# A change to a kernel

A Trainium2 kernel in raw Bass. Each change is traced through the code before it is run; then its result is given, and at the end why.

## The inputs

From the reference program:

~~~python
kernel_name = 'mk_metaformer_d4_conv_nchw256_r4_b13ede'
~~~

The reference program's inputs, by name, type and shape:

~~~text
x: float32 [4, 64, 16, 16]
L0_conv_fc_w: float32 [64, 64]
L0_conv_fc_b: float32 [64]
L0_conv_dist_w: float32 [16, 64]
L0_conv_bn_gamma: float32 [64]
L0_conv_bn_beta: float32 [64]
L0_ffn_router_w: float32 [8, 64]
L0_ffn_w1: float32 [8, 682, 64]
L0_ffn_w2: float32 [8, 64, 682]
L0_ffn_w3: float32 [8, 682, 64]
L1_conv_Wq: float32 [64, 64]
L1_conv_Wk: float32 [16, 64]
L1_conv_Wv: float32 [16, 64]
L1_conv_gamma_q: float32 [64]
L1_conv_beta_q: float32 [64]
L1_conv_gamma_v: float32 [16]
L1_conv_beta_v: float32 [16]
L1_conv_pos_w: float32 [16, 1, 7, 7]
L1_conv_pos_b: float32 [16]
L1_ffn_Wr: float32 [64, 8]
L1_ffn_br: float32 [8]
L1_ffn_W1: float32 [8, 64, 128]
L1_ffn_b1: float32 [8, 128]
L1_ffn_W2: float32 [8, 128, 64]
L1_ffn_b2: float32 [8, 64]
L1_ffn_gamma: float32 [64]
L1_ffn_beta: float32 [64]
L2_conv_w_qkv: float32 [384, 64, 3, 3]
L2_conv_head_scale: float32 [8]
L2_conv_w_out: float32 [64, 128, 1, 1]
L2_conv_gamma: float32 [64]
L2_conv_beta: float32 [64]
L2_ffn_gate_w: float32 [64, 8]
L2_ffn_gate_b: float32 [8]
L2_ffn_w1: float32 [8, 64, 256]
L2_ffn_b1: float32 [8, 256]
L2_ffn_w2: float32 [8, 256, 64]
L2_ffn_b2: float32 [8, 64]
L3_conv_w_l: float32 [32, 64, 3, 3]
L3_conv_s_l: float32 [32]
L3_conv_o_l: float32 [32]
L3_conv_w_r: float32 [32, 64, 3, 3]
L3_conv_s_r: float32 [32]
L3_conv_o_r: float32 [32]
L3_conv_w_t: float32 [32, 64, 3, 3]
L3_conv_s_t: float32 [32]
L3_conv_o_t: float32 [32]
L3_conv_w_b: float32 [32, 64, 3, 3]
L3_conv_s_b: float32 [32]
L3_conv_o_b: float32 [32]
L3_conv_w2: float32 [64, 32, 3, 3]
L3_conv_s2: float32 [64]
L3_conv_o2: float32 [64]
L3_conv_w1: float32 [64, 64, 1, 1]
L3_conv_s1: float32 [64]
L3_conv_o1: float32 [64]
L3_ffn_W_gat: float32 [64, 16]
L3_ffn_att_src: float32 [4, 4]
L3_ffn_att_dst: float32 [4, 4]
L3_ffn_b_gat: float32 [16]
L3_ffn_ln_gamma: float32 [16]
L3_ffn_ln_beta: float32 [16]
L3_ffn_W1: float32 [4, 64, 128]
L3_ffn_b1: float32 [4, 128]
L3_ffn_W2: float32 [4, 128, 64]
L3_ffn_b2: float32 [4, 64]
L3_ffn_edge_index: int32 [2, 262144]
~~~

## The kernel

This version passes the check below. Parts that the changes do not touch are left out, as marked.

~~~python
from contextlib import ExitStack
import numpy as np
import concourse.bass as bass
from concourse import mybir
F32 = mybir.dt.float32
F32R = mybir.dt.float32r
F16 = mybir.dt.float16
I32 = mybir.dt.int32
ALU = mybir.AluOpType
ACT = mybir.ActivationFunctionType
AX = mybir.AxisListType
P = 128
# ... lines 13 to 15 left out
T = B * N
NB = T // P
HALF = 512
# ... lines 19 to 36 left out
        sb = lambda name, shape: ctx.enter_context(nc.sbuf_tensor(name, shape, F32))
# ... lines 38 to 46 left out
        self.PS = ctx.enter_context(nc.psum_tensor("PS", [P, 8, HALF], F32))
# ... lines 48 to 60 left out
    do = lambda ins: m.dve_step(v, ins)
# ... lines 62 to 75 left out
def norm_scalar(a, m, padded=None):
# ... lines 77 to 82 left out
    if padded is not None:
        a.wait_ge(m.sem("padded_zero"), m.pads + 1)
        for low in range(2):
            for b in range(B):
                src = m.PS[0:C, b // 2, (b % 2) * N:(b % 2 + 1) * N].rearrange("c (h w) -> c h w", h=HH)
                a.copy(padded[low * C:(low + 1) * C, b, 1 - low:1 - low + HH, 1:1 + WW], src).then_inc(m.sem("norm_pad"), 1)
# ... lines 89 to 92 left out
        last = t.transpose(m.PS[0:C, j // 4, (j % 4) * P:(j % 4 + 1) * P], m.Xn[:, j, :], m.ident[:])
# ... lines 94 to 114 left out
def batch_stats_vector(v, m, rows, src, stats, agg, eps, gamma, beta, scale, shift, tag):
    do = lambda ins: m.dve_step(v, ins)
# ... lines 117 to 122 left out
    do(v.tensor_tensor(scale, gamma, agg[0:rows, 4:5], ALU.mult))
    do(v.tensor_tensor(agg[0:rows, 5:6], agg[0:rows, 0:1], scale, ALU.mult))
    v.tensor_tensor(shift, beta, agg[0:rows, 5:6], ALU.subtract).then_inc(m.sem(tag + "_affine"), 1)
# ... lines 126 to 130 left out
    do = lambda ins: m.dve_step(v, ins)
# ... lines 132 to 138 left out
def softmax_scalar(a, m, p, tag, k):
    a.wait_ge(m.sem(tag + "_less_max"), k)
    a.activation(p, p, ACT.Exp).then_inc(m.sem(tag + "_exp"), 1)
SENTINEL = -1.0e30
def top_mask_vector(v, m, p16, top8, marked, blocks, choices, keep, wide):
    do = lambda ins: m.dve_step(v, ins)
# ... lines 145 to 149 left out
        do(v.match_replace(out=marked[:, b, 0:wide + 8 - keep], in_to_replace=top8[:, b, :],
                           in_values=p16[:, b, 0:wide + 8 - keep], imm_value=-2 * BIG))
# ... lines 152 to 156 left out
        block = ctx.enter_context(nc.Block())
        @block.sync
        def _(sp):
            sp.dma_start(m.ident[:], w["ident"]).then_inc(loaded, 16)
            sp.dma_start(xc[:].rearrange("c (b n) -> c b n", b=B), w["x"]).then_inc(loaded, 16)
            sp.dma_start(m.XT[C:C + 1, :], w["ones"]).then_inc(loaded, 16)
            sp.wait_ge(loaded, 48)
        @block.tensor
        def _(t):
            t.wait_ge(loaded, 48)
            for j in range(NB):
                last = t.transpose(m.PS[:, 0, j * C:(j + 1) * C], xc[:, j * P:(j + 1) * P], m.ident[0:C, 0:C])
            last.then_inc(m.sem("x_turned"), 1)
        @block.vector
        def _(v):
            v.wait_ge(m.sem("x_turned"), 1)
            m.dve_step(v, v.tensor_copy(m.X[:], m.PS[:, 0, :].rearrange("p (n c) -> p n c", n=NB)))
# ... lines 174 to 176 left out
        block = ctx.enter_context(nc.Block())
        @block.tensor
        def _(t):
            for j in range(NB):
                last = t.transpose(m.PS[0:C, j // 4, (j % 4) * P:(j % 4 + 1) * P], m.X[:, j, :], m.ident[:])
            last.then_inc(m.sem("out_turned"), 1)
        @block.vector
        def _(v):
            v.wait_ge(m.sem("out_turned"), 1)
            v.tensor_copy(xc[:].rearrange("c (k f) -> c k f", k=2), m.PS[0:C, 0:2, :]).then_inc(m.sem("out_ready"), 1)
        @block.sync
        def _(sp):
            sp.wait_ge(m.sem("out_ready"), 1)
            sp.dma_start(out, xc[:].rearrange("c (b n) -> c b n", b=B)).then_inc(m.sem("stored"), 16)
            sp.wait_ge(m.sem("stored"), 16)
# ... lines 192 to 194 left out
def l0_conv_stage(nc, m, w):
    k = m.norms + 1
    with ExitStack() as ctx:
        sb = lambda name, shape: ctx.enter_context(nc.sbuf_tensor("l0c_" + name, shape, F32))
# ... lines 199 to 210 left out
        S = lambda name: m.sem("l0c_" + name)
        block = ctx.enter_context(nc.Block())
        @block.sync
        def _(sp):
            sp.dma_start(dist_w[:], w["l0_dist_w"]).then_inc(S("w"), 16)
            sp.dma_start(fc_w[:], w["l0_fc_w"]).then_inc(S("w"), 16)
            sp.dma_start(bn[:], w["l0_bn"]).then_inc(S("w"), 16)
            sp.wait_ge(S("w"), 48)
        @block.gpsimd
        def _(g):
            for k, buf in enumerate((left, right)):
                if k:
                    g.wait_ge(S("minus"), 2 * k)
                g.memset(buf[:], 0.0).then_inc(S("minus"), 1)
                g.wait_ge(S("minus"), 2 * k + 1)
                at = 64 if buf is left else 32
                g.memset(buf[at:at + EMB, :], -1.0).then_inc(S("minus"), 1)
        @block.scalar
        def _(a):
            norm_scalar(a, m)
            a.wait_ge(S("emb"), 1)
            for h in range(2):
                half = slice(h * HALF, (h + 1) * HALF)
                if h == 0:
                    a.wait_ge(S("minus"), 4)
                a.copy(right[0:EMB, half], m.PS[0:EMB, 2 + h, :]).then_inc(S("rows"), 1)
                a.mul(left[0:EMB, half], m.PS[0:EMB, 2 + h, :], 2.0).then_inc(S("rows"), 1)
                a.activation(left[32:32 + EMB, half], m.PS[0:EMB, 2 + h, :], ACT.Square).then_inc(S("rows"), 1)
                a.activation(right[64:64 + EMB, half], m.PS[0:EMB, 2 + h, :], ACT.Square).then_inc(S("rows"), 1)
# ... lines 240 to 246 left out
            for h in range(2):
                part = slice(h * HALF, (h + 1) * HALF)
                a.activation(lo[:, part], m.PS[0:C, h, :], ACT.Identity, bias=aff[:, 1:2], scale=aff[:, 0:1]).then_inc(S("act"), 1)
                a.activation(sig[:, part], m.PS[0:C, h, :], ACT.Sigmoid, bias=aff[:, 1:2], scale=aff[:, 0:1]).then_inc(S("act"), 1)
# ... lines 251 to 357 left out
def l0_ffn_stage(nc, m, w):
    with ExitStack() as ctx:
        sb = lambda name, shape, dt=F32: ctx.enter_context(nc.sbuf_tensor("l0f_" + name, shape, dt))
# ... lines 361 to 373 left out
        S = lambda name: m.sem("l0f_" + name)
# ... lines 375 to 377 left out
        block = ctx.enter_context(nc.Block())
# ... lines 379 to 386 left out
        def _(sp):
            sp.dma_start(rw[:], w["l0_rw"]).then_inc(S("w"), 16)
            sp.dma_start(sel[:], w["sel16"]).then_inc(S("w"), 16)
            for s in range(2):
                load(sp, s, s)
                load2(sp, s, s)
            with sp.Fori(0, E0 // 2 - 1) as i:
                for s in range(2):
                    sp.wait_ge(S("split"), 2 * i + (s + 1))
                    load(sp, 2 * i + (2 + s), s)
                    sp.wait_ge(S("slot_free"), 2 * i + (s + 3))
                    load2(sp, 2 * i + (2 + s), s)
# ... lines 399 to 405 left out
        def _(g):
            g.memset(zeros[:], 0.0).then_inc(S("zeros"), 1)
            g.wait_ge(S("zeros"), 1)
            for s in range(2):
                split(g, 0, s)
            for e in range(1, E0, 2):
                g.wait_ge(*((S("split"), 2) if e == 1 else (S("xgs_lo_odd"), e // 2)))
                g.wait_ge(S("xgs_hi"), e + 1)
                g.tensor_tensor(xgs[C:2 * C, e, :], xg[:, e % 4, :], xgs[0:C, e, :], ALU.subtract).then_inc(S("xgs_lo_odd"), 1)
            g.wait_ge(S("xgs_lo_odd"), E0 // 2)
            with g.Fori(0, E0 // 2 - 1) as i:
                for s in range(2):
                    split(g, i + 1, s)
        @block.tensor
        def _(t):
# ... lines 421 to 442 left out
            with t.Fori(0, E0 // 2) as i:
                def up(q):
# ... lines 445 to 450 left out
                    half = slice(h * HALF, (h + 1) * HALF)
                    for z in range(2):
                        x = xs[:, half] if z == 0 else xgs[:, bass.ds(2 * i + s, 1), half].rearrange("c e n -> c (e n)")
                        for part in (hi, lo):
                            last = t.matmul(m.PS[0:k, 2 + 2 * (q % RING0) + z, :], part[s][:, z, at:at + k], x, start=(part is hi), stop=(part is lo))
# ... lines 456 to 477 left out
        def _(a):
            norm_scalar(a, m)
            a.wait_ge(m.sem("norm_xt"), 2 * m.norms + 2)
            a.copy(xs[0:C, :], m.XT[0:C, :]).then_inc(S("xs"), 1)
            softmax_scalar(a, m, prob[:, :, 0:E0], "l0f", 1)
            a.wait_ge(S("w"), 32)
            a.copy(pick[:], sel[:]).then_inc(S("pick"), 1)
            a.wait_ge(S("gate_turned"), 1)
            a.copy(gateT[:].rearrange("e (k f) -> e k f", k=2), m.PS[0:2 * E0, 6:8, :]).then_inc(S("gateT"), 1)
            for e in range(E0):
                a.wait_ge(S("xg"), 2 * e + 2)
                a.copy(xgs[0:C, e, :], xg[:, e % 4, :]).then_inc(S("xgs_hi"), 1)
            with a.Fori(0, E0 // 2) as i:
                for q, (s, j, h) in enumerate(steps):
                    k = HT[j][1]
                    a.wait_ge(S("up"), n * i + (q + 1))
                    if q >= RING0:
                        a.wait_ge(S("hid"), n * i + (q - RING0 + 1))
                    a.activation(silu[0:k, q % RING0, :], m.PS[0:k, 2 + 2 * (q % RING0), :], ACT.Silu).then_inc(S("silu"), 1)
        @block.vector
        def _(v):
# ... lines 499 to 518 left out
            for e in range(E0):
# ... lines 520 to 522 left out
                for h in range(2):
                    half = slice(h * HALF, (h + 1) * HALF)
                    v.tensor_tensor(xg[:, e % 4, half], m.PS[0:C, 2 + 2 * (e % 2) + h, :], m.XT[0:C, half], ALU.mult).then_inc(S("xg"), 1)
                if e % 2:
                    low_half(e - 1)
            with v.Fori(0, E0 // 2) as i:
# ... lines 529 to 542 left out
def l1_conv_stage(nc, m, w):
    with ExitStack() as ctx:
        sb = lambda name, shape, dt=F32: ctx.enter_context(nc.sbuf_tensor("l1c_" + name, shape, dt))
# ... lines 546 to 561 left out
        S = lambda name: m.sem("l1c_" + name)
        rows_of = lambda j: VD if j == 0 else P
        bank = lambda j: 2 + 2 * (j % 3)
        block = ctx.enter_context(nc.Block())
        @block.sync
        def _(sp):
            for k in range(2):
                half = slice(k * C, (k + 1) * C)
                sp.dma_start(raw7[half], w["l1_wv7"]).then_inc(S("raw7"), 16)
                sp.dma_start(raw[half, 0:2, :], w["l1_wv"]).then_inc(S("raw"), 16)
                sp.dma_start(raw[half, 2:6, :], w["l1_wq"]).then_inc(S("raw"), 16)
                sp.dma_start(raw[half, 6, :], w["l1_wk"]).then_inc(S("raw"), 16)
            for dst, src in ((bn6[:, 0:2, :], "l1_bnv"), (bn6[:, 2:6, :], "l1_bnq"), (bn7[:, 0, :], "l1_bnv7")):
                sp.dma_start(dst, w[src]).then_inc(S("bn"), 16)
            for dst, src in ((pos_w, "l1_pos_w"), (pos_b, "l1_pos_b"), (pick, "l1_pick")):
                sp.dma_start(dst[:], w[src]).then_inc(S("w"), 16)
            sp.wait_ge(S("vimg"), B)
            for r in range(R1):
                sp.dma_start(vrow[r * VD:(r + 1) * VD], vimg[:, :, r:r + HH, :]).then_inc(S("vrow"), 16)
        @block.gpsimd
        def _(g):
            g.memset(zeros[:], 0.0).then_inc(S("zeros"), 1)
            g.wait_ge(S("zeros"), 1)
            g.memset(vimg[:], 0.0).then_inc(S("vzero"), 1)
            g.wait_ge(S("vzero"), 1)
            g.wait_ge(S("raw7"), 32)
            parts = [(raw7[:], hi7[:], lo7[:])] + [(raw[:, at:to, :], hi[:, at:to, :], lo[:, at:to, :]) for at, to in ((0, 2), (2, 7))]
            for k, (whole, high, low) in enumerate(parts):
                if k == 1:
                    g.wait_ge(S("raw"), 96)
                nothing = zeros[:, 0:1] if k == 0 else zeros[:, 0:1].unsqueeze(2)
                g.tensor_tensor(high, whole, nothing.broadcast_to(whole.shape), ALU.add).then_inc(S("hi"), 1)
                g.wait_ge(S("hi"), k + 1)
                g.tensor_tensor(low, whole, high, ALU.subtract).then_inc(S("split"), 1)
        @block.tensor
        def _(t):
            def project(dst_bank, rows, weights):
                for h in range(2):
                    for part in weights:
                        last = t.matmul(m.PS[0:rows, dst_bank + h, :], part, xs[:, h * HALF:(h + 1) * HALF],
                                        start=(part is weights[0]), stop=(part is weights[1]))
# ... lines 603 to 629 left out
        def _(a):
# ... lines 631 to 644 left out
            for b in range(B):
                img = m.PS[0:VD, bank(0) + b // 2, (b % 2) * N:(b % 2 + 1) * N].rearrange("c (h w) -> c h w", h=HH)
                ins = a.activation(vimg[:, b, PAD1:PAD1 + HH, PAD1:PAD1 + WW], img, ACT.Identity, bias=aff7[:, 0, 1:2], scale=aff7[:, 0, 0:1])
                ins.then_inc(S("vimg"), 1)
            a.wait_ge(S("vimg"), B)
            a.activation(junk[0:1, 0:1], m.ident[0:1, 0:1], ACT.Identity).then_inc(S("taken"), 1)
# ... lines 651 to 655 left out
            def normalise(j):
                a.activation(proj[:, j, :], proj[:, j, :], ACT.Identity, bias=aff6[:, j, 1:2], scale=aff6[:, j, 0:1]).then_inc(S("normed"), 1)
# ... lines 658 to 660 left out
            for b in range(B):
                img = slice(b * N, (b + 1) * N)
                a.activation(kk[:, img], m.PS[:, b // 2, (b % 2) * N:(b % 2 + 1) * N], ACT.Exp, bias=kmax[:, b:b + 1],
# ... lines 664 to 667 left out
            for g in range(2):
                a.wait_ge(S("pos"), g + 1)
                for b in range(B):
                    a.activation(lam[:, g, b * N:(b + 1) * N], m.PS[:, 2 + 2 * g + b // 2, (b % 2) * N:(b % 2 + 1) * N], ACT.Identity,
                                 bias=lc[:, g, b:b + 1]).then_inc(S("lam"), 1)
        @block.vector
        def _(v):
# ... lines 675 to 709 left out
            for g in range(2):
                for b in range(B):
                    img = slice(b * N, (b + 1) * N)
                    do(v.tensor_tensor_reduce(out=junk[:], in0=kk[:, img], in1=vv[:, g, img], scale=1.0, scalar=0.0,
# ... lines 714 to 730 left out
def l1_ffn_stage(nc, m, w):
    with ExitStack() as ctx:
        sb = lambda name, shape, dt=F32: ctx.enter_context(nc.sbuf_tensor("l1f_" + name, shape, dt))
# ... lines 734 to 744 left out
        cap, capm = sb("cap", [B, E1]), sb("capm", [B, E1])
# ... lines 746 to 751 left out
        S = lambda name: m.sem("l1f_" + name)
        nw = 8
        steps = [(h, e) for e in range(E1) for h in range(2)]
        block = ctx.enter_context(nc.Block())
        @block.sync
        def _(sp):
            for k in range(2):
                sp.dma_start(raw[k * C:(k + 1) * C, :, :], w["l1_w1"]).then_inc(S("raw"), 16)
            for dst, src in ((wr, "l1_wr"), (br, "l1_br"), (b1, "l1_b1"), (w2, "l1_w2"), (b2, "l1_b2"),
                             (lnw, "l1_ln"), (pickb, "pick4"), (ones, "ones4")):
                sp.dma_start(dst[:], w[src]).then_inc(S("w"), 16)
        @block.gpsimd
        def _(g):
            g.memset(zero[:], 0.0).then_inc(S("zero"), 1)
            g.memset(zeros[:], 0.0).then_inc(S("zeros"), 1)
            g.wait_ge(S("zeros"), 1)
            g.wait_ge(S("raw"), 32)
            for k in range(2):
                part = slice(k * E1 // 2, (k + 1) * E1 // 2)
                shape = [2 * C, E1 // 2, F1]
                g.tensor_tensor(hi[:, part, :], raw[:, part, :], zeros[:, 0:1].unsqueeze(2).broadcast_to(shape), ALU.add).then_inc(S("hi"), 1)
                g.wait_ge(S("hi"), k + 1)
                g.tensor_tensor(lo[:, part, :], raw[:, part, :], hi[:, part, :], ALU.subtract).then_inc(S("split"), 1)
        @block.tensor
        def _(t):
            def up(j):
# ... lines 778 to 781 left out
                for part in (hi, lo):
                    last = t.matmul(m.PS[:, 2 + j % 2, :], part[:, e, :], xs[:, h * HALF:(h + 1) * HALF], start=(part is hi), stop=(part is lo))
# ... lines 784 to 813 left out
        def _(a):
            def gelu(j):
                h, e = steps[j]
                a.wait_ge(S("up"), j + 1)
                a.activation(hid[:, j, :], m.PS[:, 2 + j % 2, :], ACT.Gelu, bias=b1[:, e:e + 1]).then_inc(S("hid"), 1)
# ... lines 819 to 824 left out
            a.activation(rt[:, 0, 0:E1], rt[:, 0, 0:E1], ACT.Exp).then_inc(S("top_exp"), 1)
# ... lines 826 to 832 left out
            for s in range(2):
                ins = a.activation(m.Y2[:, s * N:(s + 1) * N], m.PS[:, 0, s * N:(s + 1) * N], ACT.Identity, bias=b2g[:, s:s + 1])
# ... lines 835 to 838 left out
        def _(v):
# ... lines 840 to 850 left out
            v.tensor_copy(cap[:], rt[:, 0, 0:E1]).then_inc(S("soft"), 1)
            v.wait_ge(S("load"), 1)
            do(v.tensor_scalar(cap[:], m.PS[0:B, 4, 0:E1], float(T // B), None, ALU.mult))
            do(v.tensor_scalar(capm[:], cap[:], CAP1, None, ALU.is_gt))
            do(v.tensor_scalar(cap[:], cap[:], CAP1, None, ALU.max))
            do(v.reciprocal(cap[:], cap[:]))
            do(v.tensor_scalar(cap[:], cap[:], CAP1, -1.0, ALU.mult, ALU.add))
            do(v.tensor_tensor(cap[:], cap[:], capm[:], ALU.mult))
            do(v.scalar_tensor_tensor(out=rt[:, 0, 0:E1], in0=cap[:], scalar=1.0, in1=rt[:, 0, 0:E1], op0=ALU.add, op1=ALU.mult))
# ... lines 860 to 898 left out
def l2_conv_stage(nc, m, w):
    with ExitStack() as ctx:
        sb = lambda name, shape: ctx.enter_context(nc.sbuf_tensor("l2c_" + name, shape, F32))
        wqkv, wo, bn = sb("wqkv", [P, len(PAIRS), 3, P]), sb("wo", [P, 2, C]), sb("bn", [P, 2])
        hs, parity = sb("hs", [P, HEADS2]), sb("parity", [P, 2])
        head = sb("head", [P, HEADS2, P])
# ... lines 905 to 922 left out
        S = lambda name: m.sem("l2c_" + name)
# ... lines 924 to 926 left out
        block = ctx.enter_context(nc.Block())
        @block.sync
        def _(sp):
            for dst, src in ((hs, "l2_hs"), (dis, "dis"), (wqkv, "l2_wqkv"), (parity, "parity"), (head, "head"), (head8, "head8"),
                             (wo, "l2_wo"), (bn, "l2_bn")):
                sp.dma_start(dst[:], w[src]).then_inc(S("w"), 16)
        @block.tensor
        def _(t):
# ... lines 935 to 959 left out
            for g in range(HEADS2):
                for h in range(2):
# ... lines 962 to 964 left out
                    t.matmul(m.PS[:, u % 2, :], head[:, g, :], q2[:, h * HALF:(h + 1) * HALF], start=True, stop=True).then_inc(S("qn_ps"), 1)
# ... lines 966 to 968 left out
            with t.Fori(0, B // 2) as i:
# ... lines 970 to 1002 left out
        def _(a):
            norm_scalar(a, m, xp)
            a.wait_ge(S("w"), 16 * nw)
            a.activation(hs[:], hs[:], ACT.Exp, scale=-1.0).then_inc(S("minus_exp"), 1)
            a.wait_ge(S("far"), HEADS2)
            for g in range(HEADS2):
                a.activation(pb[:, g], far[:, g], ACT.Exp).then_inc(S("pb"), 1)
# ... lines 1010 to 1012 left out
            for z in range(2):
                a.activation(kz[:, z, :].rearrange("p (k f) -> p k f", k=2), m.PS[:, 2:4, :], ACT.Copy, scale=parity[:, z:z + 1]).then_inc(S("k_done"), 1)
# ... lines 1015 to 1017 left out
            a.activation(kn[:].rearrange("p z g -> p (z g)"), m.PS[:, 7, 0:NB * HEADS2], ACT.Sqrt, bias=smooth[:, 0:1]).then_inc(S("kn"), 1)
            for u in range(2 * HEADS2):
                a.wait_ge(S("qn_ps"), u + 1)
                a.activation(qn[:, u // 2, (u % 2) * HALF:(u % 2 + 1) * HALF], m.PS[:, u % 2, :], ACT.Sqrt, bias=smooth[:, 0:1]).then_inc(S("qn"), 1)
# ... lines 1022 to 1024 left out
            with a.Fori(0, B // 2) as i:
                def logs(u):
# ... lines 1027 to 1029 left out
                    for z in range(2):
                        a.activation(den[:, u % R, z * N:(z + 1) * N], qn[:, g, bass.ds((2 * i + s) * N, N)], ACT.Ln, bias=smooth[:, 0:1],
                                     scale=kn[:, bass.ds(4 * i + (2 * s + z), 1), g]).then_inc(S("den"), 1)
                def weight(u):
                    a.wait_ge(S("exponent"), n * i + (u + 1))
                    if u >= R:
                        a.wait_ge(S("att"), n * i + (u - R + 1))
                    a.activation(wgt[:, u % R, :], den[:, u % R, :], ACT.Exp).then_inc(S("wgt"), 1)
# ... lines 1038 to 1047 left out
            m.act_step(a, a.activation(m.Y[:], m.Y[:], ACT.Identity, bias=aff[0:C, 1:2], scale=aff[0:C, 0:1]))
            a.activation(m.Y[:], m.Y[:], ACT.Relu).then_inc(m.sem("y_ready"), 1)
        @block.gpsimd
        def _(g_):
            g_.memset(xp[:], 0.0).then_inc(m.sem("padded_zero"), 1)
            g_.wait_ge(m.sem("padded_zero"), m.pads + 1)
            g_.memset(vt[:], 0.0).then_inc(S("vt_zero"), 1)
            g_.wait_ge(S("vt_zero"), 1)
            g_.wait_ge(S("far"), HEADS2)
            with g_.Fori(0, B // 2) as i:
                for u, (s, g) in enumerate(steps):
                    d = den[:, u % R, :]
                    g_.wait_ge(S("den"), 2 * n * i + (2 * u + 2))
                    g_.tensor_tensor(d, far[:, g, :], d, ALU.subtract).then_inc(S("exponent"), 1)
        @block.vector
        def _(v):
# ... lines 1064 to 1088 left out
            with v.Fori(0, B // 2) as i:
# ... lines 1090 to 1117 left out
def l2_ffn_stage(nc, m, w):
    with ExitStack() as ctx:
        sb = lambda name, shape, dt=F32: ctx.enter_context(nc.sbuf_tensor("l2f_" + name, shape, dt))
# ... lines 1121 to 1132 left out
        S = lambda name: m.sem("l2f_" + name)
# ... lines 1134 to 1136 left out
        block = ctx.enter_context(nc.Block())
        @block.sync
        def _(sp):
            for r in range(2):
                sp.dma_start(raw[r * C:(r + 1) * C, :, :], w["l2_w1"]).then_inc(S("raw"), 16)
            for dst, src in ((gw, "l2_gw"), (b1, "l2_b1"), (w2, "l2_w2"), (b2, "l2_b2")):
                sp.dma_start(dst[:], w[src]).then_inc(S("w"), 16)
        @block.gpsimd
        def _(g):
            g.memset(zeros[:], 0.0).then_inc(S("zeros"), 1)
            g.wait_ge(S("zeros"), 1)
            g.wait_ge(S("raw"), 32)
            for e in range(E2):
                g.tensor_tensor(hi[:, e, :], raw[:, e, :], zeros[:, 0:1].broadcast_to([2 * C, F2]), ALU.add).then_inc(S("hi"), 1)
                g.wait_ge(S("hi"), e + 1)
                g.tensor_tensor(lo[:, e, :], raw[:, e, :], hi[:, e, :], ALU.subtract).then_inc(S("split"), 1)
        @block.tensor
        def _(t):
# ... lines 1155 to 1159 left out
            def up(q):
# ... lines 1161 to 1165 left out
                for part in (hi, lo):
                    last = t.matmul(m.PS[:, 2 + q % 4, :], part[:, e, j * P:(j + 1) * P], xs[:, h * HALF:(h + 1) * HALF],
                                    start=(part is hi), stop=(part is lo))
# ... lines 1169 to 1199 left out
        def _(a):
            norm_scalar(a, m)
            a.wait_ge(m.sem("norm_xt"), 2 * m.norms + 2)
            a.copy(xs[0:C, :], m.XT[0:C, :]).then_inc(S("xs"), 1)
            softmax_scalar(a, m, prob[:, :, 0:E2], "l2f", 1)
            a.wait_ge(S("w"), 64)
            for q, (e, h, j) in enumerate(steps):
                a.wait_ge(S("up"), q + 1)
                if q >= 4:
                    a.wait_ge(S("down"), q - 3)
                a.activation(hid[:, q % 4, :], m.PS[:, 2 + q % 4, :], ACT.Relu, bias=b1[:, e, j:j + 1]).then_inc(S("hid"), 1)
                if q == 12:
                    a.wait_ge(S("oh_turned"), 1)
                    a.wait_ge(S("keptT"), 1)
                    a.copy(ohT[:].rearrange("e (k f) -> e k f", k=2), m.PS[0:E2, 0:2, :]).then_inc(S("ohT"), 1)
# ... lines 1215 to 1267 left out
class Codes:
    def __init__(self, nc, ctx, m):
        sb = lambda name, shape, dt=F32: ctx.enter_context(nc.sbuf_tensor("l3k_" + name, shape, dt))
# ... lines 1271 to 1275 left out
        self.top, self.rounds = sb("top", [1, 3]), sb("rounds", [1, 3], I32)
# ... lines 1277 to 1284 left out
        S, do, edge, code, key = self.sem, lambda ins: self.m.dve_step(v, ins), self.edge, self.code, self.key
        v.wait_ge(S("w"), 32)
        do(v.tensor_scalar(key[:], edge[:, 1, :], float(T), 1.0, ALU.mult, ALU.add))
        do(v.scalar_tensor_tensor(out=code[:], in0=edge[:, 0, :], scalar=float(T - 1), in1=key[:], op0=ALU.min, op1=ALU.add))
# ... lines 1289 to 1293 left out
        do(v.scalar_tensor_tensor(out=key[:], in0=code[:], scalar=float(SEGS * CODES), in1=code[:], op0=ALU.is_le, op1=ALU.mult))
        self.pack_round(v, Chain(S("pack_first")), self.packed[:, 0, :])
    def pack_round(self, v, step, row):
# ... lines 1297 to 1304 left out
        v.sem_inc(self.sem("pack_turn"), 1)
# ... lines 1306 to 1309 left out
    def pack_vector(self, v):
        S, do, m = self.sem, lambda ins: self.m.dve_step(v, ins), self.m
        top, rounds = self.top, self.rounds
        def to_rounds(part):
            do(v.tensor_scalar(rounds[:, part], top[:, part], 7.0, 8.0, ALU.add, ALU.max))
            do(v.tensor_scalar(rounds[:, part], rounds[:, part], 3, None, ALU.arith_shift_right))
            do(v.tensor_copy(top[:, part], rounds[:, part]))
        v.wait_ge(S("fill_turned"), 1)
        do(v.tensor_reduce(top[:, 0:2], m.PS[0:1, 7, 0:2 * P].rearrange("o (k p) -> o k p", k=2), AX.X, ALU.max))
        to_rounds(slice(0, 2))
        do(v.tensor_scalar(top[:, 2:3], top[:, 1:2], -1.0, 1.0, ALU.add, ALU.max))
        do(v.tensor_scalar(self.packs[:], top[:, 2:3], float(PACKS - 1), None, ALU.min))
        R = v.value_load(self.packs[0:1, 0:1], min_val=1, max_val=PACKS - 1)
        step = Chain(S("pack"))
        with v.Fori(0, R) as i:
# ... lines 1325 to 1333 left out
        do(v.tensor_reduce(top[:, 2:3], m.PS[0:1, 7, 0:P], AX.X, ALU.max))
        to_rounds(slice(2, 3))
        do(v.scalar_tensor_tensor(out=top[:, 0:1], in0=top[:, 1:2], scalar=float(PACKS), in1=top[:, 0:1], op0=ALU.is_gt, op1=ALU.mult))
        do(v.tensor_tensor(top[:, 0:1], top[:, 0:1], top[:, 2:3], ALU.max))
        do(v.tensor_copy(rounds[:, 0:1], top[:, 0:1]))
# ... lines 1339 to 1341 left out
def l3_conv(nc, m, w, codes):
    with ExitStack() as ctx:
        sb = lambda name, shape: ctx.enter_context(nc.sbuf_tensor("l3c_" + name, shape, F32))
# ... lines 1345 to 1347 left out
        seq, keep, top = sb("seq", [P, T]), sb("keep", [P, T]), sb("top", [P, T])
        x2 = sb("x2", [C, T])
        S = lambda name: m.sem("l3c_" + name)
        nw = 6
        block = ctx.enter_context(nc.Block())
# ... lines 1353 to 1360 left out
        def _(sp):
            for dst, src in ((w4, "l3_w4"), (w2, "l3_w2"), (w1, "l3_w1"), (so4, "l3_so4"), (so, "l3_so"), (keep, "keep")):
                sp.dma_start(dst[:], w[src]).then_inc(S("w"), 16)
            codes.load(sp, w)
        @block.gpsimd
        def _(g):
            g.memset(xp[:], 0.0).then_inc(m.sem("padded_zero"), 1)
            g.wait_ge(m.sem("padded_zero"), m.pads + 1)
            g.memset(pp[:], 0.0).then_inc(S("pp_zero"), 1)
# ... lines 1370 to 1390 left out
        def _(a):
            norm_scalar(a, m, xp)
            a.wait_ge(S("w"), 16 * nw)
            for h in range(2):
                a.wait_ge(S("branch"), h + 1)
                for br in range(4):
                    r = slice(MID * br, MID * (br + 1))
                    for b in range(2):
                        a.activation(order(seq, br, 2 * h + b, 1).rearrange("p b h w -> p (b h) w"),
                                     m.PS[r, 2 + h, b * N:(b + 1) * N].rearrange("p (h w) -> p h w", h=HH),
                                     ACT.Relu, bias=so4[r, 1:2], scale=so4[r, 0:1]).then_inc(S("seq"), 1)
            for h in range(2):
                a.activation(x2[:, h * HALF:(h + 1) * HALF], m.PS[0:C, 4 + h, :], ACT.Identity, bias=so[:, 3:4], scale=so[:, 2:3]).then_inc(S("x2"), 1)
            a.wait_ge(S("x1"), 1)
            for h in range(2):
                a.activation(m.Y[:, h * HALF:(h + 1) * HALF], m.PS[0:C, h, :], ACT.Identity, bias=so[:, 1:2], scale=so[:, 0:1]).then_inc(S("x2"), 1)
        @block.vector
        def _(v):
            do = lambda ins: m.dve_step(v, ins)
            norm_vector(v, m, 1e-6)
            codes.code_vector(v)
            v.wait_ge(S("w"), 16 * nw)
            v.wait_ge(S("seq"), 16)
            do(v.tensor_tensor_scan(top[:], keep[:], seq[:], 0.0, ALU.mult, ALU.max))
            v.wait_ge(S("pp_zero"), 1)
            for br in range(4):
                r = slice(MID * br, MID * (br + 1))
                for b in range(B):
                    ins = v.tensor_copy(pp[r, b, 1:1 + HH, 1:1 + WW], order(top, br, b, 1).rearrange("p b h w -> p (b h) w"))
                    ins.then_inc(S("pp"), 1) if b == B - 1 else do(ins)
            codes.pack_vector(v)
            v.wait_ge(S("x2"), 4)
            do(v.tensor_tensor(m.Y[:], m.Y[:], x2[:], ALU.add))
            v.tensor_scalar(m.Y[:], m.Y[:], 0.0, None, ALU.max).then_inc(m.sem("y_ready"), 1)
            back_vector(v, m)
# ... lines 1426 to 1428 left out
def l3_edges(nc, m, w, codes, count, countT, wg, vecs):
    with ExitStack() as ctx:
        sb = lambda name, shape, dt=F32: ctx.enter_context(nc.sbuf_tensor("l3e_" + name, shape, dt))
# ... lines 1432 to 1434 left out
        part = sb("part", [P, 2, 8], I32)
        away, hot_t, hot_s = sb("away", [P, 8, SEGW], F16), sb("hot_t", [P, 8, SEGW], F16), sb("hot_s", [P, 8, T], F16)
        ident16, zero = sb("ident16", [P, P], F16), sb("zero", [1, HALF], F16)
        S = lambda name: m.sem("l3e_" + name)
        block = ctx.enter_context(nc.Block())
        @block.sync
        def _(sp):
            sp.dma_start(iota[:], w["iota"]).then_inc(S("w"), 16)
            for dst, src in ((wg, "l3_wg"), (vecs, "l3_vecs")):
                sp.dma_start(dst[:], w[src]).then_inc(m.sem("l3f_w"), 16)
        @block.vector
        def _(v):
# ... lines 1447 to 1453 left out
            def draw(values, key):
                for s in range(SEGS):
# ... lines 1456 to 1458 left out
                    with v.Fori(0, R) as i:
# ... lines 1460 to 1462 left out
                        step.go_on(v.tensor_scalar(part[:, 0, :], num[:], T_BITS, None, ALU.arith_shift_right))
                        step(v, v.tensor_scalar(part[:, 1, :], num[:], T - 1, None, ALU.bitwise_and))
                        v.wait_ge(S(f"away{s}"), 2 * i + 1)
                        step.go_on(v.tensor_copy(place[:], part[:]))
# ... lines 1467 to 1487 left out
        def _(t):
            t.wait_ge(S("const"), 1)
            R = t.value_load(codes.rounds[0:1, 0:1], min_val=1, max_val=PER // 8)
            for s in range(SEGS):
# ... lines 1492 to 1501 left out
                with t.Fori(0, R) as i:
# ... lines 1503 to 1526 left out
        def _(a):
# ... lines 1528 to 1535 left out
            for s in range(SEGS):
                a.activation(away[:, 0, 0:1], ident16[:, 0:1], ACT.Abs).then_inc(S(f"away{s}"), 1)
                with a.Fori(0, R) as i:
                    a.wait_ge(S(f"draw{s}"), 6 * i + 5)
                    for g in range(2):
                        for j in range(4 * g, 4 * g + 4):
                            last = a.activation(away[:, j, :], iota[:, 0:SEGW], ACT.Abs, bias=place[:, 0, j:j + 1], scale=-1.0)
                        last.then_inc(S(f"away{s}"), 1)
                        a.wait_ge(S(f"away{s}"), 2 * i + (g + 2))
                        a.wait_ge(S(f"free{s}"), 8 * i + 4 * (g + 1))
                        a.activation(hot_t[:, 4 * g:4 * g + 4, :], away[:, 4 * g:4 * g + 4, :], ACT.Relu, bias=unit[:], scale=-1.0).then_inc(S(f"hot_t{s}"), 1)
                    a.wait_ge(S(f"hot_t{s}"), 2 * i + 2)
                if s:
                    take(s - 1)
            norm_scalar(a, m)
            take(SEGS - 1)
            for q in range(0, 2 * NB, 2):
                a.wait_ge(S("turned"), q + 1)
                a.copy(countT[:, q % NB, (q // NB) * HALF:(q // NB + 1) * HALF], m.PS[:, q % 8, :]).then_inc(S("countT_even"), 1)
    m.norms += 1
# ... lines 1556 to 1563 stand in the diff
        count = outer.enter_context(nc.sbuf_tensor("l3_count", [P, NB, T], F32))
        countT = outer.enter_context(nc.sbuf_tensor("l3_countT", [P, NB, T], F32))
        wg = outer.enter_context(nc.sbuf_tensor("l3_wg", [C, HF3], F32))
        vecs = outer.enter_context(nc.sbuf_tensor("l3_vecs", [P, 5, HF3], F32))
        with ExitStack() as ctx:
            codes = Codes(nc, ctx, m)
            l3_conv(nc, m, w, codes)
            m.retire()
            l3_edges(nc, m, w, codes, count, countT, wg, vecs)
        with ExitStack() as ctx:
            l3_attend(nc, m, w, ctx, count, countT, wg, vecs)
def l3_attend(nc, m, w, ctx, count, countT, wg, vecs):
    sb = lambda name, shape: ctx.enter_context(nc.sbuf_tensor("l3f_" + name, shape, F32))
    w1, b1 = sb("w1", [C, E3, F3]), sb("b1", [F3, E3])
    w2, b2 = sb("w2", [F3, E3, C]), sb("b2", [1, E3, C])
    one = sb("one", [1, P])
    pick16 = ctx.enter_context(nc.sbuf_tensor("l3f_pick16", [16, 8, P], F32R))
    pick8 = ctx.enter_context(nc.sbuf_tensor("l3f_pick8", [8, 4, P], F32R))
    adT = ctx.enter_context(nc.sbuf_tensor("l3f_adT", [16, T], F32R))
    topT = ctx.enter_context(nc.sbuf_tensor("l3f_topT", [8, T], F32R))
    hi = ctx.enter_context(nc.sbuf_tensor("l3f_hi", [P, NB, 8], F32R))
    pair = sb("pair", [P, NB, 16])
    hf = sb("hf", [P, NB, HEADS3, QUAD])
    slots = sb("slots", [P, 2, HEADS3, QUAD])
    ad = sb("ad", [P, NB, 8])
    low = sb("low", [P, NB, HEADS3])
    srcw, plain, slope = sb("srcw", [P, HEADS3, T]), sb("plain", [P, HEADS3, T]), sb("slope", [P, HEADS3, T])
    top, lead = sb("top", [P, NB, HEADS3]), sb("lead", [P, NB, HEADS3])
    ring = sb("ring", [P, RING3, T])
    aggT = ring[:, 0, :]
    zero = sb("zero", [1, HALF])
    agg, sq = sb("agg", [P, NB, HF3]), sb("sq16", [P, NB, HF3])
    rden = sb("rden", [P, NB, HEADS3])
    score, top8, mark = sb("score", [P, NB, 16]), sb("top8", [P, NB, 8]), sb("mark", [P, NB, 16])
    mx, gate = sb("mx", [P, NB]), sb("gate", [P, NB, E3])
    hid = sb("hid", [P, 2 * E3, HALF])
    S = lambda name: m.sem("l3f_" + name)
    steps = [(h, e) for h in range(2) for e in range(E3)]
    expert = m.PS[:, 2:6, :].rearrange("p k (n e c) -> p (k n) e c", n=2, e=E3)
    acc = m.PS[:, 6:8, :].rearrange("p k (n h e) -> p (k n) h e", n=NB // 2, h=HEADS3)
    block = ctx.enter_context(nc.Block())
# ... lines 1605 to 1610 stand in the diff
        sp.dma_start(ring[0:16, 0, :], w["pick16"]).then_inc(S("picks"), 16)
# ... lines 1612 to 1625 stand in the diff
        for j in range(NB):
            last = t.matmul(m.PS[:, 4, j * HF3:(j + 1) * HF3], m.XT[0:C, j * P:(j + 1) * P], wg[:], start=True, stop=True)
        last.then_inc(S("h_ps"), 1)
        t.wait_ge(S("pair"), 1)
        for j in range(NB):
            last = t.transpose(m.PS[0:16, 2 + j // 4, (j % 4) * P:(j % 4 + 1) * P], pair[:, j, :], m.ident[:])
        last.then_inc(S("ad_turned"), 1)
        t.wait_ge(S("adT"), 1)
        t.wait_ge(S("pick"), 2)
        for q in range(16):
            z, h, f = q // 8, (q // 2) % 4, q % 2
            if q >= 2:
                t.wait_ge(S("wide"), q - 1)
            t.matmul(m.PS[:, 6 + q % 2, :], pick16[:, 4 * z + h, :], adT[:, f * HALF:(f + 1) * HALF], start=True, stop=True).then_inc(S("wide_ps"), 1)
        t.wait_ge(S("experts_w"), 64)
        for q, (h, e) in enumerate(steps):
            if q >= 4:
                t.wait_ge(S("gelu"), q - 3)
            t.matmul(m.PS[:, q % 4, :], w1[:, e, :], m.XT[0:C, h * HALF:(h + 1) * HALF], start=True, stop=True).then_inc(S("up"), 1)
        t.wait_ge(S("lead"), 1)
# ... lines 1646 to 1650 left out
        for q in range(8):
            h, f = q // 2, q % 2
            if q >= 2:
                t.wait_ge(S("shift"), 2 * (q - 1))
            t.matmul(m.PS[:, 6 + q % 2, :], pick8[:, h, :], topT[:, f * HALF:(f + 1) * HALF], start=True, stop=True).then_inc(S("lead_wide"), 1)
        t.wait_ge(S("zero"), 2)
        t.wait_ge(S("gelu"), len(steps))
        for f in range(2):
            last = t.matmul(m.PS[:, f, :], zero[:, 0:P], zero[:], start=True, stop=False, skip_group_check=True)
        last.then_inc(S("acc"), RING3)
        for k in range(NB // 2):
            for n in range(2):
                t.matmul(m.PS[:, 2 + k, n * E3 * C:(n + 1) * E3 * C], one[:], b2[:].rearrange("o e c -> o (e c)"),
                         start=(n == 0), stop=False, skip_group_check=True)
        for j in range(NB):
            for e in range(E3):
                q = steps.index((j // 4, e))
                last = t.matmul(expert[:, j, e, :], hid[:, q, (j % 4) * P:(j % 4 + 1) * P], w2[:, e, :], start=False,
                                stop=(j % 2 == 1 and e == E3 - 1), skip_group_check=True)
# ... lines 1670 to 1677 stand in the diff
                for f in range(2):
                    last = t.matmul(m.PS[rows, f, :], slots[:, u // HEADS3, head(u), :], buffer(u)[:, f * HALF:(f + 1) * HALF],
                                    start=False, stop=False, skip_group_check=True, tile_position=(0, QUAD * head(u)))
                last.then_inc(S("acc"), 1)
        for f in range(2):
            last = t.matmul(m.PS[:, f, :], zero[:, 0:P], zero[:], start=False, stop=True, skip_group_check=True)
        last.then_inc(S("sums"), 1)
        t.wait_ge(S("aggT"), 2)
        for j in range(NB):
            last = t.transpose(m.PS[:, 6 + j // 4, (j % 4) * P:(j % 4 + 1) * P], aggT[:, j * P:(j + 1) * P], m.ident[:])
        last.then_inc(S("agg"), 1)
    @block.scalar
    def _(a):
        a.wait_ge(S("picks"), 32)
        a.copy(pick16[:].rearrange("r e p -> r (e p)"), ring[0:16, 0, :]).then_inc(S("pick"), 1)
        a.copy(pick8[:].rearrange("r e p -> r (e p)"), ring[0:8, 1, 0:HALF]).then_inc(S("pick"), 1)
        a.wait_ge(S("ad_turned"), 1)
        a.copy(adT[:].rearrange("e (k f) -> e k f", k=2), m.PS[0:16, 2:4, :]).then_inc(S("adT"), 1)
        for q in range(16):
            z, h, f = q // 8, (q // 2) % 4, q % 2
            a.wait_ge(S("wide_ps"), q + 1)
            dst = srcw if z == 0 else plain
            a.copy(dst[:, h, f * HALF:(f + 1) * HALF], m.PS[:, 6 + q % 2, :]).then_inc(S("wide"), 1)
        a.wait_ge(S("experts_w"), 64)
        for q, (h, e) in enumerate(steps):
            a.wait_ge(S("up"), q + 1)
            a.activation(hid[:, q, :], m.PS[:, q % 4, :], ACT.Gelu, bias=b1[:, e:e + 1]).then_inc(S("gelu"), 1)
# ... lines 1705 to 1727 stand in the diff
        a.wait_ge(S("var"), 1)
        a.activation(m.stat[:, 2, :], m.stat[:, 1, :], ACT.Sqrt).then_inc(S("dev"), 1)
        a.wait_ge(S("less_max"), 1)
        a.activation(score[:, :, 0:E3], score[:, :, 0:E3], ACT.Exp).then_inc(S("top_exp"), 1)
    @block.vector
    def _(v):
        do = lambda ins: m.dve_step(v, ins)
        v.memset(one[:], 1.0).then_inc(S("zero"), 1)
        v.memset(zero[:], 0.0).then_inc(S("zero"), 1)
        do(v.memset(hf[:], 0.0))
        do(v.memset(hf[:, :, :, E3:E3 + 1], 1.0))
        v.wait_ge(S("h_ps"), 1)
        do(v.tensor_copy(hf[:, :, :, 0:E3], m.PS[:, 4, 0:NB * HF3].rearrange("p (n h e) -> p n h e", n=NB, h=HEADS3)))
        v.wait_ge(S("w"), 32)
        heads = agg[:].rearrange("p n (h e) -> p n h e", h=HEADS3)
        for z in range(2):
            do(v.tensor_tensor(heads, hf[:, :, :, 0:E3], vecs[:, 3 + z:4 + z, :].rearrange("p o (h e) -> p o h e", h=HEADS3)
                               .broadcast_to([P, NB, HEADS3, E3]), ALU.mult))
            do(v.tensor_reduce(ad[:, :, HEADS3 * z:HEADS3 * (z + 1)], heads, AX.X, ALU.add))
        def halves(x, k):
            do(v.tensor_copy(hi[:, :, 0:k], x))
            do(v.tensor_copy(pair[:, :, 0:k], hi[:, :, 0:k]))
            return v.tensor_tensor(pair[:, :, k:2 * k], x, hi[:, :, 0:k], ALU.subtract)
        halves(ad[:], 8).then_inc(S("pair"), 1)
        do(v.tensor_scalar(low[:], ad[:, :, 0:HEADS3], SLOPE, None, ALU.mult))
        for h in range(HEADS3):
            v.wait_ge(S("wide"), 2 * h + 2)
            for j in range(NB):
                do(v.tensor_tensor_reduce(out=ring[:, RING3 - 1, :], in0=count[:, j, :], in1=srcw[:, h, :], scale=1.0, scalar=-3 * BIG,
                                          op0=ALU.add, op1=ALU.max, accum_out=top[:, j, h:h + 1]))
        do(v.tensor_tensor(top[:], top[:], ad[:, :, HEADS3:8], ALU.add))
# ... lines 1759 to 1764 stand in the diff
            half = slice(f * HALF, (f + 1) * HALF)
            v.wait_ge(S("lead_wide"), q + 1)
            v.scalar_tensor_tensor(out=slope[:, h, half], in0=plain[:, h, half], scalar=SLOPE, in1=m.PS[:, 6 + q % 2, :],
# ... lines 1768 to 1784 stand in the diff
                          hf[:, block_of(i, u), :, :].rearrange("p n h e -> p (n h e)")).then_inc(S("slot"), 1)
# ... lines 1786 to 1799 stand in the diff
        for u in range(RING3):
            turn(NB // 2 - 1, u, last=True)
        v.wait_ge(S("agg"), 1)
        do(v.tensor_scalar(rden[:].unsqueeze(3), acc[:, :, :, E3:E3 + 1], 1e-16, None, ALU.add))
        do(v.reciprocal(rden[:], rden[:]))
        full = [P, NB, HF3]
        for h in range(HEADS3):
            do(v.tensor_tensor(agg[:, :, h * E3:(h + 1) * E3], acc[:, :, h, 0:E3], rden[:, :, h:h + 1].broadcast_to([P, NB, E3]), ALU.mult))
        do(v.tensor_tensor(agg[:], agg[:], vecs[:, 0:1, :].broadcast_to(full), ALU.add))
        mean8, var8, dev8, rdev8 = (m.stat[:, j, :] for j in range(4))
        do(v.tensor_reduce(mean8, agg[:], AX.X, ALU.add))
        do(v.tensor_scalar(mean8, mean8, 1.0 / HF3, None, ALU.mult))
        do(v.tensor_tensor(agg[:], agg[:], over(mean8, full), ALU.subtract))
        do(v.tensor_tensor(sq[:], agg[:], agg[:], ALU.mult))
        do(v.tensor_reduce(var8, sq[:], AX.X, ALU.add))
        v.tensor_scalar(var8, var8, 1.0 / HF3, 1e-5, ALU.mult, ALU.add).then_inc(S("var"), 1)
        v.wait_ge(S("dev"), 1)
        do(v.reciprocal(rdev8, dev8))
        do(v.tensor_tensor(agg[:], agg[:], over(rdev8, full), ALU.mult))
        do(v.tensor_tensor(agg[:], agg[:], vecs[:, 1:2, :].broadcast_to(full), ALU.mult))
        do(v.tensor_tensor(agg[:], agg[:], vecs[:, 2:3, :].broadcast_to(full), ALU.add))
        do(v.tensor_reduce(score[:, :, 0:E3], agg[:].rearrange("p n (h e) -> p n e h", h=HEADS3), AX.X, ALU.add))
        do(v.tensor_scalar(score[:, :, 0:E3], score[:, :, 0:E3], 1.0 / HEADS3, None, ALU.mult))
# ... lines 1823 to 1831 left out
        gated = lambda e: ring[:, e, 0:HALF].rearrange("p (n c) -> p n c", n=NB)
# ... lines 1833 to 1845 left out
def tap_pairs(taps):
    rest = taps.shape[3:]
    out = np.zeros((2, C, len(PAIRS)) + rest, np.float32)
    for j, (dy, dx) in enumerate(PAIRS):
        for low in range(2):
            if dy + low < 3:
                out[low, :, j] = taps[dy + low, dx]
    return out.reshape((P, len(PAIRS)) + rest)
def layout(i):
# ... lines 1855 to 1909 left out
    w["head"] = np.repeat(w["head8"][:, :, None], P, axis=2)
# ... lines 1911 to 1945 left out
~~~

## The check

Each version is built for the chip and then run in the instruction-level simulator with its race detector on. The run must end, and the outputs must be finite and agree with the reference within bounds. A version can fail by a data race, a semaphore race, a deadlock, NaN or inf, wrong values, a read of memory that it has not written, or a refusal by the build. The simulator fills memory that was never written with NaN and refuses most reads of bytes that still belong to an earlier tile. The race detector takes semaphore waits and drains, with what follows from them, as order. Queue order serves between TensorE's matmuls and transposes, except in the row-tile case below; on another engine it does not order a compute instruction's write after an earlier compute instruction's read, whatever the distance. It also counts as data races, when nothing orders them, two engines on one PSUM bank and 32-partition quadrant, reads included; two matmuls from different row tiles of one tiling mode into one bank and quadrant; and two Pool instructions in which different Q7 cores both read or both write the same 16 partitions, the cores being counted from each operand's start partition. A wait on an engine's compute instruction covers its earlier compute instructions. Most reads of SBUF or PSUM bytes last written under another tensor's name are refused, padding included.

## Change 1, to the kernel above

~~~diff
--- before.py
+++ after.py
@@ -1556,8 +1556,6 @@
 E3, HEADS3, F3 = 4, 4, 128
 HF3 = HEADS3 * E3
 SLOPE = 0.2
-DVE_HEADS, POOL_HEADS = (1, 3), (0, 2)
-LOW_AHEAD, MAX_AHEAD = 4, 3
 RING3 = 2 * HEADS3
 def l3_stage(nc, m, w):
     with ExitStack() as outer:
@@ -1605,6 +1603,7 @@
     block_of = lambda i, u: bass.ds(2 * i + u // HEADS3, 1)
     head = lambda u: u % HEADS3
     buffer = lambda u: ring[:, u % RING3, :]
+    other = lambda u: srcw[:, u % HEADS3, :]
     counts_of = lambda i, u: countT[:, block_of(i, u), :].rearrange("p a n -> p (a n)")
     @block.sync
     def _(sp):
@@ -1612,14 +1611,6 @@
         sp.dma_start(ring[0:8, 1, 0:HALF], w["pick8"]).then_inc(S("picks"), 16)
         for dst, src in ((w1[:], w["l3_fw1"]), (b1[:], w["l3_fb1"]), (w2[:], w["l3_fw2"]), (b2[:], w["l3_fb2"].unsqueeze(0))):
             sp.dma_start(dst, src).then_inc(S("experts_w"), 16)
-    @block.gpsimd
-    def _(g):
-        with g.Fori(0, NB // 2) as i:
-            for u in range(RING3):
-                if u % HEADS3 in POOL_HEADS:
-                    g.wait_ge(S("exp"), RING3 * i + (u + 1))
-                    g.sem_inc(S("pool_turn"), 1)
-                    g.tensor_tensor(ring[:, u, :], ring[:, u, :], counts_of(i, u), ALU.mult).then_inc(S("e_pool"), 1)
     @block.tensor
     def _(t):
         t.wait_ge(S("w"), 32)
@@ -1670,8 +1661,7 @@
         last.then_inc(S("experts"), 1)
         with t.Fori(0, NB // 2) as i:
             for u in range(RING3):
-                mine, by = (POOL_HEADS, S("e_pool")) if head(u) in POOL_HEADS else (DVE_HEADS, S("e_dve"))
-                t.wait_ge(by, 2 * len(mine) * i + (len(mine) * (u // HEADS3) + mine.index(head(u)) + 1))
+                t.wait_ge(S("weighed"), RING3 * i + (u + 1))
                 if head(u) == 0:
                     t.wait_ge(S("slot"), 2 * i + (u // HEADS3 + 1))
                 rows = slice(QUAD * head(u), QUAD * (head(u) + 1))
@@ -1705,23 +1695,14 @@
         a.wait_ge(S("lead_turned"), 1)
         a.copy(topT[:].rearrange("e (k f) -> e k f", k=2), m.PS[0:8, 6:8, :]).then_inc(S("topT"), 1)
         a.wait_ge(S("shift"), 16)
-        def low_part(i, u):
+        def exps(i, u):
             a.wait_ge(S("acc"), RING3 * i + (u + 1))
-            a.activation(buffer(u), slope[:, head(u), :], ACT.Identity, bias=low[:, block_of(i, u), head(u)]).then_inc(S("low_part"), 1)
-        def exp(i, u):
-            a.wait_ge(S("capped"), RING3 * i + (u + 1))
-            a.activation(buffer(u), buffer(u), ACT.Exp).then_inc(S("exp"), 1)
-        def turn(i, u, last=False):
-            exp(i, u)
-            if not last or u + LOW_AHEAD < RING3:
-                low_part(i, u + LOW_AHEAD)
-        for u in range(LOW_AHEAD):
-            low_part(0, u)
-        with a.Fori(0, NB // 2 - 1) as i:
+            a.activation(buffer(u), plain[:, head(u), :], ACT.Exp, bias=ad[:, block_of(i, u), head(u)]).then_inc(S("exp"), 1)
+            a.wait_ge(S("larger"), RING3 * i + (u + 1))
+            a.activation(other(u), slope[:, head(u), :], ACT.Exp, bias=low[:, block_of(i, u), head(u)]).then_inc(S("exp"), 1)
+        with a.Fori(0, NB // 2) as i:
             for u in range(RING3):
-                turn(i, u)
-        for u in range(RING3):
-            turn(NB // 2 - 1, u, last=True)
+                exps(i, u)
         a.wait_ge(S("sums"), 1)
         for f in range(2):
             a.copy(aggT[:, f * HALF:(f + 1) * HALF], m.PS[:, f, :]).then_inc(S("aggT"), 1)
@@ -1759,6 +1740,7 @@
         do(v.scalar_tensor_tensor(out=top[:], in0=top[:], scalar=SLOPE, in1=top[:], op0=ALU.mult, op1=ALU.max))
         do(v.tensor_scalar(lead[:], top[:], -1.0, None, ALU.mult))
         halves(lead[:], HEADS3).then_inc(S("lead"), 1)
+        v.sem_inc(S("larger"), HEADS3)
         v.wait_ge(S("wide"), 16)
         for q in range(8):
             h, f = q // 2, q % 2
@@ -1768,17 +1750,12 @@
                                    op0=ALU.mult, op1=ALU.add).then_inc(S("shift"), 1)
             v.wait_ge(S("shift"), 2 * q + 1)
             v.tensor_tensor(plain[:, h, half], plain[:, h, half], m.PS[:, 6 + q % 2, :], ALU.add).then_inc(S("shift"), 1)
-        def exponent(i, u):
-            v.wait_ge(S("low_part"), RING3 * i + (u + 1))
-            v.scalar_tensor_tensor(out=buffer(u), in0=plain[:, head(u), :], scalar=ad[:, block_of(i, u), head(u)], in1=buffer(u),
-                                   op0=ALU.add, op1=ALU.max).then_inc(S("larger"), 1)
-        def cap(i, u):
-            v.wait_ge(S("larger"), RING3 * i + (u + 1))
-            v.tensor_scalar(buffer(u), buffer(u), 0.0, None, ALU.min).then_inc(S("capped"), 1)
-        def times_count(i, u):
-            if head(u) in DVE_HEADS:
-                v.wait_ge(S("exp"), RING3 * i + (u + 1))
-                v.tensor_tensor(buffer(u), buffer(u), counts_of(i, u), ALU.mult).then_inc(S("e_dve"), 1)
+        def larger(i, u):
+            v.wait_ge(S("exp"), 2 * RING3 * i + 2 * (u + 1))
+            v.tensor_tensor(buffer(u), buffer(u), other(u), ALU.max).then_inc(S("larger"), 1)
+        def weigh(i, u):
+            v.wait_ge(S("larger"), RING3 * i + (u + 1 + HEADS3))
+            v.scalar_tensor_tensor(out=buffer(u), in0=buffer(u), scalar=1.0, in1=counts_of(i, u), op0=ALU.min, op1=ALU.mult).then_inc(S("weighed"), 1)
         def slot(i, u):
             v.wait_ge(S("acc"), RING3 * i + (u + HEADS3))
             v.tensor_copy(slots[:, (u // HEADS3) % 2, :, :].rearrange("p h e -> p (h e)"),
@@ -1786,14 +1763,11 @@
         def turn(i, u, last=False):
             if head(u) == HEADS3 - 1 and not (last and u == RING3 - 1):
                 slot(i, u + 1)
-            for part, ahead in ((exponent, MAX_AHEAD), (cap, MAX_AHEAD - 1), (times_count, 0)):
-                if not last or u + ahead < RING3:
-                    part(i, u + ahead)
+            if not last or u + 1 < RING3:
+                larger(i, u + 1)
+            weigh(i, u)
         slot(0, 0)
-        for u in range(MAX_AHEAD):
-            exponent(0, u)
-            if u:
-                cap(0, u - 1)
+        larger(0, 0)
         with v.Fori(0, NB // 2 - 1) as i:
             for u in range(RING3):
                 turn(i, u)
~~~

### Trace

1. Diff inventory, in order.
- Constants `DVE_HEADS`, `POOL_HEADS`, `LOW_AHEAD` and `MAX_AHEAD` go.
- New `other(u)` = `srcw[:, u % 4, :]`.
- The Pool block goes: semaphores `pool_turn` and `e_pool`, and the multiply by counts for heads 0 and 2.
- TensorE: the `e_pool`/`e_dve` waits become `weighed >= 8i+u+1`.
- ScalarE: `low_part`/`exp` become `exps`, with two Exp activations into ring slot u and `srcw` head u%4, `exp` +2 per turn.
- VectorE: `v.sem_inc(S("larger"), HEADS3)` after `lead`.
- VectorE: `exponent`, `cap` and `times_count` become `larger` (max) and `weigh` (min 1, times counts), one turn ahead.
- Prologue: `larger(0, 0)`.

2. Constants. RING3 = 8, HEADS3 = 4. Block indices `2*i + u//4` over NB//2 trips, with j//4 choosing two halves, give NB = 8 and 4 trips. No printed line still uses the removed names. Lines 1823-1831 and 1833-1845 are unseen.

3. Does ScalarE overwrite ring slot u too early? `acc` starts at 8 through `last.then_inc(S("acc"), RING3)`. Matmul pair (i,u) brings it to 8+8i+u+1. `exps(i,u)` waits for 8i+u+1, which is exactly pair (i-1,u). Trip 0, u=0: 1, met by the first 8. Trip 1, u=0: 9, after pair (0,0). Trip 3, u=7: 32, after pair (2,7). Pair (i-1,u) itself followed `weighed`, so VectorE's accesses to the slot are finished too.

4. First use of the ring slots. Slots 0 and 1 held the picks, read by ScalarE copies. TensorE waits `pick` 2 before producing `acc`, so ScalarE's own read-then-write is carried by semaphores rather than queue order. Slot 7 was the junk output of `tensor_tensor_reduce`, wrapped in `do`. VectorE then produces `shift`, and ScalarE has `a.wait_ge(S("shift"), 16)`.

5. Is `srcw` free when `exps(0,0)` writes it? Its ScalarE writers increment `wide`, and VectorE waits `wide` 16 before the shift loop. Its VectorE readers are the reductions before `lead`. ScalarE's `shift` 16 wait covers both. The bare `sem_inc` can fire from the sequencer before an earlier VectorE instruction completes, but the `srcw` reductions were already waited for through `do`; the `shift` wait supplies that order too. TensorE does not read `srcw`.

6. `srcw` reuse at later turns. After `larger(i,u)` the semaphore is 4+8i+u+1. `exps(i,u)` waits 8i+u+1 before writing `other(u)`, equal to completion of `larger(i,u-4)`, the last reader of that head. u=4, i=0: 5, after `larger(0,0)`. i=1, u=0: 9, after `larger(0,4)`. i=3, u=7: 32, after `larger(3,3)`. Exact in every trip.

7. Does `larger` see both exponentials? `exp` counts 16i+2(u+1) after the second activation of turn u. `larger(i,u)` waits for that number: 2, 4, ..., then 18 for `larger(0,8)`, which is (1,0); the last is 64 for `larger(3,7)`. `buffer(8)` is slot 0, `other(8)` is head 0, both matching (1,0).

8. Does `weigh` read a finished maximum? It waits `8*i + (u + 1 + 4)`, the value after `larger(i,u)`. For i=0, u=0 this is 5. The Trainium skill's VectorE page warns that the pipeline flush does not make a same-engine read-after-write safe; this semaphore wait does. The already issued `larger(i,u+1)` touches another slot.

9. Can the mixed increments of `larger` race? The `sem_inc` of 4 precedes the prologue on VectorE's stream. `larger(0,0)` cannot start before `exp` is 2, which needs ScalarE past `larger >= 1`, so the 4 is already there. Waits 1 to 4 are met by that increment alone, which comes first: `larger(0,0)` raises it to 5. All later increments come from VectorE in order. No wait can be met by two alternatives.

10. TensorE. `weighed` rises once per turn: 8i+u+1 after `weigh(i,u)`. The wait is identical, ending at 32. `slots` waits are untouched: `slot(i,4)` needs `acc` 8i+8, pair (i-1,7); `slot(i,8)` needs 8i+12, pair (i,3).

11. Is there a cycle? VectorE in turn (0,7): `slot(0,8)` needs pair (0,3), weighed at turn 3; `larger(0,8)` needs `exps(1,0)`, which needs `acc` 9 (pair (0,0)) and `larger` 9 (`larger(0,4)`), both past. Turn (0,3): `slot(0,4)` needs `acc` 8, present; `larger(0,4)` needs `exps(0,4)`, which needs `acc` 5 and `larger` 5, present. General turn u: `larger(i,u+1)` depends on `larger(i,u-3)` and pair (i-1,u+1), both earlier. The last trip skips u+1=8 through `if not last or u + 1 < RING3`. No cycle.

12. Removed Pool multiply: all eight turns now go through `weigh`, so each head is multiplied by counts exactly once. `countT` has only VectorE as reader; its writers belong to the earlier stage's block.

13. Arithmetic. Before: exp(min(0, max(slope+low, plain+ad))) * count. Now: min(1, max(exp(plain+ad), exp(slope+low))) * count. Exp is increasing, so the two agree apart from table rounding. `bias=ad[...]` and `bias=low[...]` pair with `plain` and `slope` as the removed lines did.

14. Could Exp overflow where the cap used to protect it? For real edges the argument is at most about 0. For non-edges it is the difference between a logit and the row's top; over 88 would be needed. The logits come from normalised rows, so ordinary rows stay small. A row with no edge would have a huge negative top; whether self edges are added lies in left-out lines. Even an inf there would become 1 under min and then 0 by the count; only a report of inf on the way would matter. This is the remaining doubt.

15. Operands. Activations are SBUF to SBUF with [P,1] biases. `tensor_tensor` max and `scalar_tensor_tensor` have both inputs on partition 0, so no quadrant difference. No tensor was added, so space is unchanged. In-place writes have identical patterns.

16. After the loop, `aggT` (slot 0) is written after `sums`, which follows every matmul and hence every `weigh`.

17. Weighing: every count meets its producer exactly. The riskiest new access is ScalarE writing `other(u)` over `srcw`, closed by `a.wait_ge(S("larger"), RING3 * i + (u + 1))` with the 4 credit and, on the first uses, by `shift` 16. The overflow question in step 14 is a possibility only. The forecast is a pass.

Verdict before the run: it passes the check (chance of passing: 86 in 100).

### Result

The version produced NaN or inf.

~~~text
NonfiniteError: dt.float32@l3f_plain_set:[[4096, 128], [1, 1024]]_acted has 2657 nonfinite elements, 2.027130126953125%
~~~

## Trying a fix

Step 14 found it: the ScalarE Exp over head 0 of `l3f_plain`, 128 by 1024, left 2657 nonfinite elements. A repair that keeps both exponentials must cap each argument at 0 before either Exp, since column and row parts meet only there.

~~~diff
--- before.py
+++ after.py
@@ -1697,8 +1697,7 @@
         a.wait_ge(S("shift"), 16)
         def exps(i, u):
-            a.wait_ge(S("acc"), RING3 * i + (u + 1))
-            a.activation(buffer(u), plain[:, head(u), :], ACT.Exp, bias=ad[:, block_of(i, u), head(u)]).then_inc(S("exp"), 1)
-            a.wait_ge(S("larger"), RING3 * i + (u + 1))
-            a.activation(other(u), slope[:, head(u), :], ACT.Exp, bias=low[:, block_of(i, u), head(u)]).then_inc(S("exp"), 1)
+            a.wait_ge(S("capped"), 2 * RING3 * i + 2 * (u + 1))
+            a.activation(buffer(u), buffer(u), ACT.Exp).then_inc(S("exp"), 1)
+            a.activation(other(u), other(u), ACT.Exp).then_inc(S("exp"), 1)
         with a.Fori(0, NB // 2) as i:
             for u in range(RING3):
@@ -1751,4 +1750,9 @@
             v.wait_ge(S("shift"), 2 * q + 1)
             v.tensor_tensor(plain[:, h, half], plain[:, h, half], m.PS[:, 6 + q % 2, :], ALU.add).then_inc(S("shift"), 1)
+        def cap(i, u):
+            v.wait_ge(S("acc"), RING3 * i + (u + 1))
+            v.tensor_scalar(buffer(u), plain[:, head(u), :], ad[:, block_of(i, u), head(u)], 0.0, ALU.add, ALU.min).then_inc(S("capped"), 1)
+            v.wait_ge(S("larger"), RING3 * i + (u + 1))
+            v.tensor_scalar(other(u), slope[:, head(u), :], low[:, block_of(i, u), head(u)], 0.0, ALU.add, ALU.min).then_inc(S("capped"), 1)
         def larger(i, u):
             v.wait_ge(S("exp"), 2 * RING3 * i + 2 * (u + 1))
@@ -1764,8 +1768,13 @@
             if head(u) == HEADS3 - 1 and not (last and u == RING3 - 1):
                 slot(i, u + 1)
+            if not last or u + 2 < RING3:
+                cap(i, u + 2)
             if not last or u + 1 < RING3:
                 larger(i, u + 1)
             weigh(i, u)
+        v.wait_ge(S("shift"), 16)
         slot(0, 0)
+        cap(0, 0)
+        cap(0, 1)
         larger(0, 0)
         with v.Fori(0, NB // 2 - 1) as i:
~~~

Both Exp inputs are now at most 0, so neither branch can overflow. VectorE waits for `shift` 16 before reading `plain` and `slope`, for `acc` before a ring slot and for `larger` before a `srcw` head; `capped` reaches 16i+2(u+1) per turn. Capping runs two turns ahead and needs only earlier pairs and maxima. The remaining risks are the counts and a `tensor_scalar` with a moving [P,1] scalar beside an immediate; a pass is likely. Chance of passing: 87 in 100.

The patched version passed the check.

The run confirms that capping both sums at 0 before Exp removes the failure; the separate `slope` cap was not tested alone, nor the version run on a chip. It cures the overflow. VectorE takes over the bias adds as two more instructions per turn, and `ALU.min` in `weigh` is now nearly idle. "must cap each argument at 0" overstates: a positive bound below the overflow limit also serves. "Step 14 found it": as a doubt only.

## Why change 1 failed

The rule that decides is the check's finiteness test on an activation's result, whatever later instructions make of it. The shift by `lead` bounds the argument only for real edges; for a pair without an edge it can exceed about 88.7, where fp32 exp overflows. The message does not name the elements, and the lines that fill `count` are left out, so that they are pairs without an edge is inferred from how `top` is formed. Before the change, `v.tensor_scalar(buffer(u), buffer(u), 0.0, None, ALU.min)` stood ahead of Exp.

On a chip the result is likely unharmed: by IEEE arithmetic max keeps inf, `min` with 1.0 gives 1, and a count of 0 gives 0 (not run).

The trace in hindsight. Step 14 reached the right place and closed it wrongly. It wrote "The logits come from normalised rows, so ordinary rows stay small", which does not bound the logits: the values then pass through `wg`, `vecs` and a sum over channels, and no printed line limits them for pairs without an edge. The removed `cap` showed that this loop never exponentiated a positive argument before.

The same step noted that "only a report of inf on the way would matter" and then treated it as remote, although the check lists "NaN or inf" among the ways in which a version fails. Rows with no edge are not needed for the fault: in an ordinary row a non-edge's logit can exceed the row's top by that much. A row with no edge would, through its huge `lead`, spoil a whole column of 128 elements of the tile, and 2657 is not a multiple of 128.

Step 13 called the two forms equal "apart from table rounding". That serves for the value that `weigh` writes, but says nothing of the intermediate.

To carry over. When a change moves a clamp from before an Exp to after it, bound the Exp's argument over every element computed, masked ones included. A later min or a zero factor does not keep the intermediate finite.
